# A change to a kernel

A Trainium2 kernel in raw Bass. Each change is traced through the code before it is run; then its result is given, and at the end why.

## The inputs

From the reference program:

~~~python
kernel_name = 'mk_xattn_ffn_d1_seqx_r4_6728f7'
~~~

The reference program's inputs, by name, type and shape:

~~~text
x: float32 [4, 1024, 256]
ctx_1024: float32 [4, 64, 256]
L0_xattn_Wq: float32 [256, 256]
L0_xattn_bq: float32 [256]
L0_xattn_Wk: float32 [256, 256]
L0_xattn_bk: float32 [256]
L0_xattn_Wv: float32 [256, 256]
L0_xattn_bv: float32 [256]
L0_ffn_gate_w: float32 [256, 8]
L0_ffn_w1: float32 [8, 256, 1024]
L0_ffn_w2: float32 [8, 1024, 256]
~~~

## The kernel

This version passes the check below. Parts that the changes do not touch are left out, as marked.

~~~python
from contextlib import ExitStack
import concourse.bass as bass
# ... lines 3 to 9 stand in the diff
ACT = mybir.ActivationFunctionType
AX = mybir.AxisListType
P = 128
EPS = 1e-5
def wait_count(eng, sem, n):
    if isinstance(n, int) and n <= 0:
        return
    eng.wait_ge(sem, n)
def build(nc, x, ctx_in, Wq, bq, Wk, bk, Wv, bv, gate_w, w1, w2, out):
    B, T, C = x.shape
    S = ctx_in.shape[1]
    E, _, H = w1.shape
    CAP = 2 * T // E
    TC = T // P
    NC = B * TC
    KC = C // P
    HC = H // P
    GT = 4
    NG = NC // GT
    GB = TC // GT
    LB = CAP // P
    UB = 2
    NU = B // UB
# ... lines 33 to 39 stand in the diff
    EX = E + 1
    SX = S + EX
    CX = C + EX
    assert KC == 2 and UT == 512 and B * S == 2 * P and NC * E == 256
    xn_dram = nc.dram_tensor("xn_rows", (B * T, C), F32, kind="Internal").ap()
    pr_dram = nc.dram_tensor("prob_rows", (B * T, E), F32, kind="Internal").ap()
# ... lines 46 to 50 left out
    with ExitStack() as stack:
        def sb(name, shape, dt):
            return stack.enter_context(nc.sbuf_tensor(name, shape, dt))
        def sem(name):
            return stack.enter_context(nc.semaphore(name))
        bank = [stack.enter_context(nc.psum_tensor(f"bank{i}", [P, 512], F32)) for i in range(4)]
# ... lines 57 to 72 stand in the diff
        ctx_sb = sb("ctx_sb", [P, KC, C], F32)
        bk_sb = sb("bk_sb", [P, KC], F32)
# ... lines 75 to 79 left out
        wkT = sb("wkT", [P, KC, C], F32)
# ... lines 81 to 83 left out
        qk_bias = sb("qk_bias", [P, B, S], F32)
        v_sb = sb("v_sb", [S, B, CX], F32)
# ... lines 86 to 93 stand in the diff
        score = sb("score", [P, GT, S], F32)
        nmax = sb("nmax", [P, GT], F32)
        prb = sb("prb", [P, GT, S], F32)
        psums = sb("psums", [P, GT], F32)
        prbT = sb("prbT", [S, GT * P], F32)
# ... lines 99 to 103 left out
        ss2 = sb("ss2", [P, NC], F32)
        ve2 = sb("ve2", [P, NC], F32)
        rs2 = sb("rs2", [P, NC], F32)
        nb2 = sb("nb2", [P, NC], F32)
        gmax = sb("gmax", [P, NC], F32)
# ... lines 109 to 127 stand in the diff
        w2raw = sb("w2raw", [P, HC, C], F32)
        w1hi = sb("w1hi", [P, HC, KC, P], F32R)
        w1lo = sb("w1lo", [P, HC, KC, P], F32R)
        w2hi = sb("w2hi", [P, HC, C], F32R)
        w2lo = sb("w2lo", [P, HC, C], F32R)
        xg = [sb(f"xg{g}", [P, NL, C], F32) for g in range(NU)]
        pg = [sb(f"pg{g}", [P, NL, E], F32) for g in range(NU)]
        pcol = [sb(f"pcol{g}", [P, NL], F32) for g in range(NU)]
        xhi = [sb(f"xhi{g}", [P, KC, UT], F32R) for g in range(NU)]
        xlo = [sb(f"xlo{g}", [P, KC, UT], F32R) for g in range(NU)]
# ... lines 138 to 147 left out
        consts = sem("consts")
        bits_set = sem("bits_set")
# ... lines 150 to 159 left out
        stats1 = sem("stats1")
        mean1 = sem("mean1")
        var1 = sem("var1")
        rstd1 = sem("rstd1")
        xc_ready = sem("xc_ready")
        xc_turned = sem("xc_turned")
        xcT_ready = sem("xcT_ready")
        scored = sem("scored")
        score_ready = sem("score_ready")
# ... lines 169 to 176 left out
        squared = sem("squared")
        ve2_ready = sem("ve2_ready")
        rstd2 = sem("rstd2")
# ... lines 180 to 183 left out
        settled = sem("settled")
        xn_stored = sem("xn_stored")
# ... lines 186 to 202 stand in the diff
        sidx_ready = sem("sidx_ready")
        raw_loaded = sem("raw_loaded")
        w1_hi = sem("w1_hi")
        w2_hi = sem("w2_hi")
        first_split = sem("first_split")
# ... lines 208 to 213 stand in the diff
        pcol_ready = sem("pcol_ready")
        ff1_done = sem("ff1_done")
# ... lines 216 to 220 left out
        dve_passed = sem("dve_passed")
        pe_passed = sem("pe_passed")
        pool_passed = sem("pool_passed")
# ... lines 224 to 229 stand in the diff
            for j in range(LAST + 1):
                body(j)
                if j in after:
                    after[j]()
            with eng.Fori(LAST + 1, NG) as j:
# ... lines 235 to 240 stand in the diff
            return x_all[:].rearrange("p b c d -> p (b c) d")[:, bass.ts(g, GT), :]
        def run_experts(eng, body):
# ... lines 243 to 247 left out
        def _(sp):
# ... lines 249 to 252 left out
            sp.dma_start(xcols(0), x_g[:, 0, 0]).then_inc(x_first, 16)
# ... lines 254 to 265 left out
            def step(j):
# ... lines 267 to 274 left out
            sp.wait_ge(soft, 6)
            sp.dma_start(pr_v, prob[:].rearrange("p b c e -> p b (c e)")).then_inc(pr_stored, 16)
# ... lines 277 to 283 left out
            run_experts(sp, load_next)
# ... lines 285 to 321 stand in the diff
                                   ALU.subtract).then_inc(first_split, 1)
            for j in range(HC - 1):
# ... lines 324 to 339 stand in the diff
                    at = bass.IndirectOffsetOnAxis(ap=sidx[:, g * NL + i:g * NL + i + 1], axis=0)
                    pool.indirect_dma_start(out=out_rows, out_offset=at, in_=ysb[g][:, i, :], in_offset=None,
# ... lines 342 to 361 stand in the diff
                pool.sem_inc(settled, 1)
            pool.wait_ge(rows_stored, 16 * NG)
# ... lines 364 to 366 left out
        def _(act):
            act.wait_ge(folded, 1)
            act.activation(ctxT[:].rearrange("p k s -> p (k s)"), bank[0][:], ACT.Copy).then_inc(ctxT_ready, 1)
            def setup():
                act.wait_ge(kv_loaded, 48)
                act.wait_ge(folded, 3)
                act.activation(kT[:, 0], bank[3][:, 0:256], ACT.Identity, bias=bk_sb[:, 0:1]).then_inc(kT0_ready, 1)
# ... lines 374 to 379 left out
                act.activation(wvT[:, :, C:CX], wide[:, 2, 16:16 + KC * EX].rearrange("p (k s) -> p k s", k=KC),
                               ACT.Copy).then_inc(wvT_ready, 1)
                act.activation(bv_ext[:, C:CX], wide[0:1, 2, 64:64 + EX], ACT.Copy).then_inc(wvT_ready, 1)
            def values():
                act.wait_ge(folded, 9)
                act.activation(v_sb[:], wide[0:S, :, 0:CX], ACT.Copy).then_inc(v_ready, 1)
            def step(j):
                if active(j, 1):
                    g = j - 1
                    for k in range(KC):
                        act.wait_ge(xc_turned, KC * g + k + 1)
                        act.activation(xcT[:, k], bank[k][:], ACT.Copy).then_inc(xcT_ready, 1)
                if active(j, 2):
# ... lines 393 to 405 stand in the diff
                    act.wait_ge(extra_ready, 3 * g + 3)
                    m, ss = columns_of(nm2, g), columns_of(ss2, g)
                    for i in range(GT):
                        act.wait_ge(x1_ready, GT * g + i + 1)
                        act.activation(sq[:, i, :], xcols(g)[:, i, :], ACT.Square, bias=m[:, i:i + 1],
                                       accum_out=ss[:, i:i + 1]).then_inc(squared, 1)
# ... lines 412 to 419 left out
            act.wait_ge(soft, 3)
            pr = prob[:].rearrange("p b c e -> p (b c e)")
            act.activation(pr, pr, ACT.Exp).then_inc(gexp, 1)
            act.wait_ge(rows_stored, 16 * NG)
            act.wait_ge(nb2_ready, 1)
            with act.Fori(0, NG) as g:
                m, rs = columns_of(nb2, g), columns_of(rs2, g)
                for i in range(GT):
# ... lines 428 to 433 stand in the diff
                act.activation(w2hi[:, j], w2raw[:, j], ACT.Copy).then_inc(w2_hi, 1)
            act.wait_ge(raw_loaded, 32)
            for j in range(HC):
# ... lines 437 to 445 stand in the diff
                    act.wait_ge(h_split, n - 1)
                act.activation(hraw[s % 2][:], bank[s % 2][:], ACT.Gelu).then_inc(gelu_done, 1)
            def y_rows(g, e):
# ... lines 449 to 452 left out
                for i in range(NL):
                    a = act.activation(ysb[g][:, i, :], bank[4 + 2 * g + i // 2][:, (i % 2) * C:(i % 2 + 1) * C],
# ... lines 455 to 461 stand in the diff
                for s in range(ST):
                    if s in (1, 2):
                        x_part(1, s - 1, 2 * NU * e + 2 + s)
                    if s in (10, 11) and not last:
                        x_part(0, s - 10, 2 * NU * (e + 1) + s - 9)
# ... lines 467 to 484 left out
        @block.tensor
# ... lines 486 to 492 stand in the diff
                    for r in range(2):
                        t = turn(dst[:, k * 256 + r * P:k * 256 + (r + 1) * P], src[:, r, k * P:(k + 1) * P])
# ... lines 495 to 541 left out
            def step(j):
# ... lines 543 to 569 left out
                if active(j, 2):
# ... lines 571 to 574 left out
                    wait_count(pe, x1_ready, GT * g)
                    for i in range(GT):
                        t = pe.matmul(wide[:, i, 0:CX], prbT[:, i * P:(i + 1) * P],
# ... lines 578 to 621 stand in the diff
                if j == 0:
                    pe.wait_ge(x_split, 2 * NU * e + 2 * (g + 1))
# ... lines 624 to 633 left out
            def ff2(s, n, e):
# ... lines 635 to 638 left out
                for i in range(NL):
                    o = bank[4 + 2 * g + i // 2][:, (i % 2) * C:(i % 2 + 1) * C]
                    for m, (hh, w) in enumerate(((hhi, w2hi), (hhi, w2lo), (hlo, w2hi))):
                        t = pe.matmul(o, hh[s % 4][:, i * P:(i + 1) * P], w[:, j, :],
# ... lines 643 to 656 stand in the diff
                for s in range(ST):
                    if s + 2 < ST:
                        ff1(s + 2, ST * e + s + 2, e)
# ... lines 660 to 678 stand in the diff
                dve.wait_ge(folded, 3)
                dve.tensor_scalar(kT[:, 1], wide[:, 3, 0:256], bk_sb[:, 1:2], None, ALU.add).then_inc(kT1_ready, 1)
                dve.wait_ge(folded, 4)
                for k in range(KC):
                    dve.tensor_tensor(qk[:, k, :, S:S + E], gate_sb[:, k].unsqueeze(1).to_broadcast([P, B, E]),
                                      wide[:, 2, 0:E].unsqueeze(1).to_broadcast([P, B, E]),
                                      ALU.subtract).then_inc(gate_ready, 1)
                dve.wait_ge(folded, 7)
                dve.tensor_copy(qk_bias[:].rearrange("p b s -> p (b s)"), wide[:, 1, 0:B * S]).then_inc(qk_bias_ready, 1)
# ... lines 688 to 708 stand in the diff
                    def residual(i):
                        dve.scalar_tensor_tensor(out=xcg[:, i, :], in0=wide[:, i, 0:C], scalar=rinv[:, i:i + 1],
                                                 in1=xcg[:, i, :], op0=ALU.mult, op1=ALU.add).then_inc(x1_ready, 1)
                    dve.wait_ge(attended, g + 1)
                    dve.wait_ge(rinv_ready, g + 1)
                    dve.tensor_tensor(extra_v[:], wide[:, :, C:CX], rinv[:].unsqueeze(2).to_broadcast([P, GT, EX]),
                                      ALU.mult).then_inc(extra_ready, 1)
                    residual(0)
                    dve.wait_ge(extra_ready, 3 * g + 1)
                    dve.tensor_tensor(ex, ex, extra_v[:], ALU.add).then_inc(extra_ready, 1)
                    residual(1)
                    dve.wait_ge(extra_ready, 3 * g + 2)
                    dve.scalar_tensor_tensor(out=columns_of(nm2, g).unsqueeze(2), in0=ex[:, :, E:EX], scalar=-1.0,
                                             in1=columns_of(nm1, g).unsqueeze(2),
# ... lines 723 to 728 stand in the diff
                    dve.wait_ge(rstd1, g + 1)
                    if isinstance(g, int) and g == 0:
# ... lines 731 to 737 stand in the diff
                    dve.tensor_copy(columns_of(extra, g),
                                    bank[2][:, 0:GT * SX].rearrange("p (i s) -> p i s", i=GT)[:, :, S:SX])
                if active(j, 2):
                    g = j - 2
                    dve.wait_ge(exp_done, g + 1)
                    wait_count(dve, x1_ready, GT * g)
                    dve.reciprocal(rinv[:], psums[:]).then_inc(rinv_ready, 1)
                if active(j, 1):
# ... lines 746 to 757 stand in the diff
            dve.tensor_reduce(gmax[:], logits, AX.X, ALU.max).then_inc(soft, 1)
            dve.wait_ge(soft, 2)
            dve.tensor_tensor(pr, logits, gmax[:].unsqueeze(2).to_broadcast([P, NC, E]), ALU.subtract).then_inc(soft, 1)
            dve.wait_ge(gexp, 1)
            dve.tensor_reduce(gsum[:], pr, AX.X, ALU.add).then_inc(soft, 1)
            dve.wait_ge(soft, 4)
# ... lines 764 to 857 stand in the diff
                dve.wait_ge(gelu_done, n + 1)
                dve.tensor_copy(hhi[s % 4][:], hraw[s % 2][:]).then_inc(h_hi, 1)
                dve.wait_ge(h_hi, n + 1)
                dve.tensor_tensor(hlo[s % 4][:], hraw[s % 2][:], hhi[s % 4][:].bitcast(F32),
                                  ALU.subtract).then_inc(h_split, 1)
# ... lines 863 to 876 stand in the diff
                for s in range(ST):
                    if s == 0:
# ... lines 879 to 905 stand in the diff
                        dve.tensor_tensor(w1lo[:, j], w1raw[:, :, bass.ts(j, P)], w1hi[:, j].bitcast(F32),
                                          ALU.subtract).then_inc(w1_split, 1)
                    if s > HC and not last:
                        j = s - HC - 1
                        dve.wait_ge(w2_hi, HC * (e + 1) + j + 1)
                        dve.tensor_tensor(w2lo[:, j], w2raw[:, j], w2hi[:, j].bitcast(F32),
                                          ALU.subtract).then_inc(w2_split, 1)
# ... lines 913 to 932 left out
~~~

## The check

Each version is built for the chip and then run in the instruction-level simulator with its race detector on. The run must end, and the outputs must be finite and agree with the reference within bounds. A version can fail by a data race, a semaphore race, a deadlock, NaN or inf, wrong values, a read of memory that it has not written, or a refusal by the build. The simulator fills memory that was never written with NaN and refuses most reads of bytes that still belong to an earlier tile.

## Change 1, to the kernel above

~~~diff
--- before.py
+++ after.py
@@ -3,7 +3,6 @@
 from concourse import mybir
 F32 = mybir.dt.float32
 F32R = mybir.dt.float32r
-BF16 = mybir.dt.bfloat16
 F16 = mybir.dt.float16
 I32 = mybir.dt.int32
 ALU = mybir.AluOpType
@@ -33,7 +32,7 @@
     NL = UB * LB
     UT = NL * P
     ST = NU * HC
-    BITS, RB = 30, 2
+    BITS, RB = 30, 3
     KT = 2 ** RB - 1
     ROUNDS = BITS // RB
     HB = B // 2
@@ -57,16 +56,17 @@
         wide = stack.enter_context(nc.psum_tensor("wide", [P, 4, 512], F32))
         bank += [wide[:, i] for i in range(4)]
         identf = sb("identf", [P, P], F32)
-        identb = sb("identb", [P, P], BF16)
-        onesb = sb("onesb", [P, P], BF16)
-        before = sb("before", [P, P], BF16)
+        onesb = sb("onesb", [P, P], F16)
+        before = sb("before", [P, P], F16)
         ones_row = sb("ones_row", [1, P], F32)
-        slot_no = sb("slot_no", [P, P], F16)
-        tok_no = sb("tok_no", [P, B, TC, E], F32)
+        slot_no = sb("slot_no", [P, P, TC], F16)
+        tok_no = sb("tok_no", [P, B, E, TC], F16)
+        warm = sb("warm", [P, 1], F32)
+        go_on = sb("go_on", [P, 2, B, E, TC], F16)
         row0 = sb("row0", [P, B * LB], F32)
         neghalf = sb("neghalf", [P, NC], F32)
         inv_c = sb("inv_c", [P, P], F32)
-        cand_off = sb("cand_off", [P, B, KT, E], I32)
+        step_bits = sb("step_bits", [P, ROUNDS, KT + 1, E], I32)
         wk_sb = sb("wk_sb", [P, KC, C], F32)
         wq_sb = sb("wq_sb", [P, KC, C], F32)
         wv_sb = sb("wv_sb", [P, KC, C], F32)
@@ -86,8 +86,8 @@
         x_all = sb("x_all", [P, B, TC, C], F32)
         st1 = sb("st1", [P, GT, 6], F32)
         mv1 = sb("mv1", [P, GT, 2], F32)
-        ve1 = sb("ve1", [P, GT], F32)
-        rs1 = sb("rs1", [P, GT], F32)
+        ve1 = sb("ve1", [P, NC], F32)
+        rs1 = sb("rs1", [P, NC], F32)
         nm1 = sb("nm1", [P, NC], F32)
         xc = sb("xc", [P, GT, C], F32)
         xcT = sb("xcT", [P, KC, GT * P], F32)
@@ -109,19 +109,17 @@
         gsum = sb("gsum", [P, NC], F32)
         prob = sb("prob", [P, B, TC, E], F32)
         floor_ = sb("floor", [P, B, E], F32)
-        cand = sb("cand", [P, B, KT, E], I32)
-        over = sb("over", [P, B, TC, KT * E], BF16)
+        cand = sb("cand", [P, B, KT + 1, E], F32)
+        over = sb("over", [P, B, TC, KT * E], F16)
         reached = sb("reached", [P, B, KT + 1, E], F32)
-        above = sb("above", [P, B, TC, E], BF16)
-        tied = sb("tied", [P, B, TC, E], BF16)
-        pos_a = sb("pos_a", [P, B, TC, E], F32)
-        pos_t = sb("pos_t", [P, B, TC, E], F32)
-        second = sb("second", [P, B, TC, E], F32)
-        slot_of = sb("slot_of", [P, B * TC, E], F32)
-        tok_val = sb("tok_val", [P, B * TC, E, LB], F16)
-        slot_e = sb("slot_e", [P, B * TC], F32)
-        val_e = sb("val_e", [P, B * TC, LB], F16)
-        onehot = sb("onehot", [P, B * TC, P], F16)
+        mask = sb("mask", [P, 2, B, E, TC], F16)
+        upto = sb("upto", [P, 2, B, E, TC], F16)
+        place = sb("place", [P, 2, B, E, TC], F16)
+        slot_any = sb("slot_any", [P, B, E, TC], F16)
+        second = sb("second", [P, B, E, TC], F16)
+        slot_of = sb("slot_of", [P, B, E, TC], F16)
+        tok_val = sb("tok_val", [P, B, E, LB, TC], F16)
+        onehot = sb("onehot", [P, B, P, TC], F16)
         gidx = sb("gidx", [P, B * LB], I32)
         sidx = sb("sidx", [P, B * LB], I32)
         w1raw = sb("w1raw", [P, KC, H], F32)
@@ -186,17 +184,16 @@
         soft = sem("soft")
         gexp = sem("gexp")
         pr_stored = sem("pr_stored")
-        floor_set = sem("floor_set")
-        off_ready = [sem(f"off_ready{h}") for h in range(2)]
+        bits_ready = sem("bits_ready")
         cand_ready = [sem(f"cand_ready{h}") for h in range(2)]
         over_ready = [sem(f"over_ready{h}") for h in range(2)]
         counted = [sem(f"counted{h}") for h in range(2)]
         reached_ready = [sem(f"reached_ready{h}") for h in range(2)]
         floor_ready = [sem(f"floor_ready{h}") for h in range(2)]
         masks = sem("masks")
+        summed = sem("summed")
         ranked = sem("ranked")
         placed = sem("placed")
-        col_ready = sem("col_ready")
         onehot_ready = sem("onehot_ready")
         listed = sem("listed")
         gidx_ready = sem("gidx_ready")
@@ -208,6 +205,7 @@
         w1_split = sem("w1_split")
         w2_split = sem("w2_split")
         gathered = [sem(f"gathered{g}") for g in range(NU)]
+        prob_gathered = [sem(f"prob_gathered{g}") for g in range(NU)]
         xg_turned = sem("xg_turned")
         x_hi = sem("x_hi")
         x_split = sem("x_split")
@@ -224,6 +222,7 @@
         def keep_wait(eng, passed):
             eng.sem_inc(passed, 1)
         LAST = 3
+        N_CONST = 13
         def active(j, stage):
             return not isinstance(j, int) or 0 <= j - stage < NG
         def run_steps(eng, body, after={}):
@@ -235,6 +234,10 @@
                 body(j)
             for j in range(NG, NG + LAST):
                 body(j)
+                if j in after:
+                    after[j]()
+        def counts(h):
+            return bank[h][:, 0:HB * (KT + 1) * E].rearrange("p (b n) -> p b n", b=HB)
         def columns_of(ap, g):
             return ap[:, bass.ts(g, GT)]
         def xcols(g):
@@ -285,37 +288,44 @@
         @block.gpsimd
         def _(pool):
             pool.memset(identf[:], 0.0).then_inc(bits_set, 1)
-            pool.memset(identb[:], 0.0).then_inc(bits_set, 1)
             pool.memset(before[:], 1.0).then_inc(bits_set, 1)
             pool.memset(ones_row[:], 1.0).then_inc(consts, 1)
             pool.memset(inv_c[:], 1.0 / C).then_inc(consts, 1)
             pool.memset(qk[:, :, :, SX - 1:SX], 1.0 / C).then_inc(consts, 1)
             pool.memset(neghalf[:], -0.5).then_inc(consts, 1)
+            pool.memset(go_on[:], 1.0).then_inc(bits_set, 1)
             pool.wait_ge(bits_set, 3)
-            for m in (identf, identb):
-                pool.affine_select(out=m[:], in_=m[:], compare_op=ALU.not_equal, fill=1.0, base=0,
-                                   pattern=[[-1, P]], channel_multiplier=1).then_inc(consts, 1)
+            pool.affine_select(out=identf[:], in_=identf[:], compare_op=ALU.not_equal, fill=1.0, base=0,
+                               pattern=[[-1, P]], channel_multiplier=1).then_inc(consts, 1)
             pool.affine_select(out=before[:], in_=before[:], compare_op=ALU.is_gt, fill=0.0, base=0,
                                pattern=[[1, P]], channel_multiplier=-1).then_inc(consts, 1)
             pool.memset(onesb[:], 1.0).then_inc(consts, 1)
             pool.memset(floor_[:], 0.0).then_inc(consts, 1)
-            pool.iota(cand_off[:], [[0, B], [1, KT], [0, E]], base=1, channel_multiplier=0).then_inc(consts, 1)
-            pool.iota(slot_no[:], [[1, P]], base=1, channel_multiplier=0,
+            pool.memset(go_on[:, :, :, :, 0:1], 0.0).then_inc(consts, 1)
+            pool.iota(step_bits[:], [[0, ROUNDS], [1, KT + 1], [0, E]], base=0, channel_multiplier=0).then_inc(consts, 1)
+            pool.iota(slot_no[:], [[1, P], [0, TC]], base=1, channel_multiplier=0,
                       allow_small_or_imprecise_dtypes=True).then_inc(consts, 1)
-            pool.iota(tok_no[:], [[0, B], [1, TC], [0, E]], base=0, channel_multiplier=TC,
+            pool.iota(tok_no[:], [[0, B * E], [1, TC]], base=0, channel_multiplier=TC,
                       allow_small_or_imprecise_dtypes=True).then_inc(consts, 1)
             pool.iota(row0[:], [[T, B], [0, LB]], base=0, channel_multiplier=0,
                       allow_small_or_imprecise_dtypes=True).then_inc(consts, 1)
-            pool.wait_ge(consts, 4)
+            pool.wait_ge(consts, N_CONST)
             def step(j):
                 if active(j, 0):
                     g = j
+                    wait_count(pool, xc_turned, KC * g)
+                    pool.wait_ge(mean1, g + 1)
+                    pool.tensor_tensor(xc[:], xcols(g), columns_of(nm1, g).unsqueeze(2).to_broadcast([P, GT, C]),
+                                       ALU.add).then_inc(xc_ready, 1)
                     pool.wait_ge(var1, g + 1)
-                    wait_count(pool, score_ready, g)
-                    pool.tensor_tensor(rs1[:], ve1[:], neghalf[:, 0:GT], ALU.pow).then_inc(rstd1, 1)
-            run_steps(pool, step)
-            pool.wait_ge(ve2_ready, 1)
-            pool.tensor_tensor(rs2[:], ve2[:], neghalf[:], ALU.pow).then_inc(rstd2, 1)
+                    pool.tensor_tensor(columns_of(rs1, g), columns_of(ve1, g), neghalf[:, 0:GT],
+                                       ALU.pow).then_inc(rstd1, 1)
+            def factors(lo, hi, n):
+                pool.wait_ge(ve2_ready, n)
+                pool.tensor_tensor(rs2[:, lo:hi], ve2[:, lo:hi], neghalf[:, lo:hi], ALU.pow).then_inc(rstd2, 1)
+            run_steps(pool, step, {NG: lambda: factors(0, NC - 3 * GT, 1), NG + 1: lambda: factors(NC - 3 * GT, NC - 2 * GT, 2),
+                                   NG + 2: lambda: factors(NC - 2 * GT, NC - GT, 3)})
+            factors(NC - GT, NC, 4)
             for j in range(HC):
                 pool.wait_ge(w1_hi, j + 1)
                 pool.tensor_tensor(w1lo[:, j], w1raw[:, :, bass.ts(j, P)], w1hi[:, j].bitcast(F32),
@@ -324,16 +334,15 @@
                 pool.wait_ge(w2_hi, j + 1)
                 pool.tensor_tensor(w2lo[:, j], w2raw[:, j], w2hi[:, j].bitcast(F32),
                                    ALU.subtract).then_inc(first_split, 1)
-            def gather(g, e):
-                keep_wait(pool, pool_passed)
+            def gather_to(dst, rows, g, done):
                 for i in range(NL):
                     at = bass.IndirectOffsetOnAxis(ap=gidx[:, g * NL + i:g * NL + i + 1], axis=0)
-                    pool.indirect_dma_start(out=xg[g][:, i, :], out_offset=None, in_=xn_dram,
-                                            in_offset=at).then_inc(gathered[g], 16)
-                for i in range(NL):
-                    at = bass.IndirectOffsetOnAxis(ap=gidx[:, g * NL + i:g * NL + i + 1], axis=0)
-                    pool.indirect_dma_start(out=pg[g][:, i, :], out_offset=None, in_=pr_dram,
-                                            in_offset=at).then_inc(gathered[g], 16)
+                    pool.indirect_dma_start(out=dst[g][:, i, :], out_offset=None, in_=rows,
+                                            in_offset=at).then_inc(done[g], 16)
+            def gather(g):
+                keep_wait(pool, pool_passed)
+                gather_to(xg, xn_dram, g, gathered)
+                gather_to(pg, pr_dram, g, prob_gathered)
             def scatter(g):
                 keep_wait(pool, pool_passed)
                 for i in range(NL):
@@ -342,20 +351,22 @@
                                             compute_op=ALU.add).then_inc(rows_added, 16)
             pool.wait_ge(xn_stored, 16 * B)
             pool.wait_ge(pr_stored, 16)
-            pool.wait_ge(gidx_ready, 1)
-            gather(0, 0)
-            gather(1, 0)
+            for g in range(NU):
+                pool.wait_ge(gidx_ready, g + 1)
+                gather_to(xg, xn_dram, g, gathered)
+            for g in range(NU):
+                gather_to(pg, pr_dram, g, prob_gathered)
             def expert(e, last):
                 if not last:
-                    pool.wait_ge(gidx_ready, e + 2)
+                    pool.wait_ge(gidx_ready, NU * (e + 2))
                     pool.wait_ge(xg_turned, 2 * NU * e + 4)
-                    gather(0, e + 1)
+                    gather(0)
                 pool.wait_ge(sidx_ready, e + 1)
                 pool.wait_ge(y_ready, 2 * e + 1)
                 scatter(0)
                 if not last:
                     pool.wait_ge(pcol_ready, 2 * e + 2)
-                    gather(1, e + 1)
+                    gather(1)
                 pool.wait_ge(y_ready, 2 * e + 2)
                 scatter(1)
                 pool.wait_ge(rows_added, 16 * NU * NL * (e + 1))
@@ -393,13 +404,6 @@
                     g = j - 2
                     act.wait_ge(prb_turned, g + 1)
                     act.activation(prbT[:], bank[3][0:S, :], ACT.Copy).then_inc(prbT_ready, 1)
-                if active(j, 0):
-                    g = j
-                    act.wait_ge(mean1, g + 1)
-                    m = columns_of(nm1, g)
-                    for i in range(GT):
-                        a = act.activation(xc[:, i, :], xcols(g)[:, i, :], ACT.Identity, bias=m[:, i:i + 1])
-                    a.then_inc(xc_ready, 1)
                 if active(j, 3):
                     g = j - 3
                     wait_count(act, squared, GT * g)
@@ -428,6 +432,7 @@
                     a = act.activation(xcols(g)[:, i, :], xcols(g)[:, i, :], ACT.Identity, bias=m[:, i:i + 1],
                                        scale=rs[:, i:i + 1])
                 a.then_inc(xn2_ready, 1)
+            act.activation(warm[:], neghalf[:, 0:1], ACT.Gelu)
             def w1_part(j, n):
                 act.activation(w1hi[:, j], w1raw[:, :, bass.ts(j, P)], ACT.Copy).then_inc(w1_hi, 1)
             def w2_part(j, n):
@@ -437,9 +442,9 @@
                 w1_part(j, 0)
             for j in range(HC - 1):
                 w2_part(j, 0)
-            def x_part(g, k, n):
+            def x_part(g, k, n, src=2):
                 act.wait_ge(xg_turned, n)
-                act.activation(xhi[g][:, k], bank[2][:], ACT.Copy).then_inc(x_hi, 1)
+                act.activation(xhi[g][:, k], bank[src][:], ACT.Copy).then_inc(x_hi, 1)
             def gelu(s, n):
                 act.wait_ge(ff1_done, n + 1)
                 if not (isinstance(n, int) and n < 2):
@@ -455,7 +460,7 @@
                                        ACT.Copy, scale=pcol[g][:, i:i + 1])
                 a.then_inc(y_ready, 1)
             for k in range(KC):
-                x_part(0, k, k + 1)
+                x_part(0, k, k + 1, 2 - k)
             gelu(0, 0)
             gelu(1, 1)
             def expert(e, last):
@@ -486,7 +491,7 @@
         def _(pe):
             def turn(dst, src, ident=identf):
                 return pe.transpose(dst, src, ident[:])
-            pe.wait_ge(consts, 6)
+            pe.wait_ge(consts, N_CONST)
             pe.wait_ge(kv_loaded, 48)
             for dst, src in ((bank[0], ctx_sb), (bank[1], wk_sb)):
                 for k in range(KC):
@@ -578,44 +583,30 @@
                                       v_sb[:, bass.ds(g // GB, 1), :], start=True, stop=True)
                     t.then_inc(attended, 1)
             run_steps(pe, step, {1: values})
-            pe.wait_ge(consts, 13)
             with pe.Fori(0, ROUNDS) as r:
                 for h in range(2):
                     pe.wait_ge(over_ready[h], r + 1)
                     for c in range(TC):
-                        t = pe.matmul(bank[h][:, 0:HB * KT * E].rearrange("p (b n) -> p b n", b=HB), onesb[:],
+                        t = pe.matmul(counts(h)[:, :, E:], onesb[:],
                                       over[:, h * HB:(h + 1) * HB, c, :], start=(c == 0), stop=(c == TC - 1))
                     t.then_inc(counted[h], 1)
-            pe.wait_ge(masks, 2)
-            def shape4(ap):
-                return ap.rearrange("p (b c e) -> p b c e", b=B, c=TC)
-            def over_all(ap):
-                return ap.unsqueeze(2).to_broadcast([P, B, TC, E])
-            for dst, m in ((bank[2], above), (bank[3], tied)):
-                o = shape4(dst[:, 0:NC * E])
-                for c in range(TC):
-                    pe.matmul(o, before[:], over_all(m[:, :, c, :]), start=(c == 0), stop=False,
-                              skip_group_check=True)
-                if m is tied:
-                    for c in range(TC):
-                        pe.matmul(o, onesb[:], over_all(above[:, :, c, :]), start=False, stop=False,
-                                  skip_group_check=True)
-                for c in range(TC):
-                    t = pe.matmul(o[:, :, c:TC, :], identb[:],
-                                  m[:, :, c, :].unsqueeze(2).to_broadcast([P, B, TC - c, E]),
-                                  start=False, stop=(c == TC - 1), skip_group_check=True)
-                t.then_inc(ranked, 1)
-            def list_batch(b, n):
+            pe.wait_ge(summed, 2)
+            sums = upto[:].rearrange("p m b e c -> p (m b e) c")[:, :, TC - 1]
+            pe.matmul(bank[2][:, 0:2 * B * E], before[:], sums, start=True, stop=False, skip_group_check=True)
+            pe.matmul(bank[2][:, B * E:2 * B * E], onesb[:], sums[:, 0:B * E], start=False, stop=True,
+                      skip_group_check=True).then_inc(ranked, 1)
+            def list_batch(b, e, n, dst=3):
                 pe.wait_ge(onehot_ready, n)
                 for c in range(TC):
-                    t = pe.matmul(bank[3][:, b * LB:(b + 1) * LB], onehot[:, b * TC + c, :], val_e[:, b * TC + c, :],
+                    t = pe.matmul(bank[dst][:, b * LB:(b + 1) * LB], onehot[:, b, :, c],
+                                  tok_val[:, b, bass.ds(e, 1), :, c].rearrange("p e l -> p (e l)"),
                                   start=(c == 0), stop=(c == TC - 1))
                 t.then_inc(listed, 1)
-            def turn_rows(g, k, n, first=False):
-                if not first:
+            def turn_rows(g, k, n, src=None):
+                if src is None:
                     pe.wait_ge(x_split, n)
                 for i in range(NL):
-                    t = turn(bank[2][:, i * P:(i + 1) * P], xg[g][:, i, k * P:(k + 1) * P])
+                    t = turn(bank[src or 2][:, i * P:(i + 1) * P], xg[g][:, i, k * P:(k + 1) * P])
                 t.then_inc(xg_turned, 1)
             def ff1(s, n, e):
                 g, j = s // HC, s % HC
@@ -643,14 +634,11 @@
                                       start=(j == 0 and m == 0 and i % 2 == 0), stop=(j == HC - 1 and m == 2),
                                       skip_group_check=True)
                 t.then_inc(ff2_done, 1)
-            pe.wait_ge(placed, 2)
             for b in range(B):
-                list_batch(b, b + 1)
-            pe.wait_ge(gathered[0], 16 * 2 * NL)
-            pe.wait_ge(ranked, 2)
-            pe.wait_ge(placed, 3)
+                list_batch(b, 0, b + 1, 3 if b < UB else 0)
+            pe.wait_ge(gathered[0], 16 * NL)
             for k in range(KC):
-                turn_rows(0, k, k, first=(k == 0))
+                turn_rows(0, k, k, src=2 - k)
             ff1(0, 0, 0)
             ff1(1, 1, 0)
             def expert(e, last):
@@ -660,19 +648,23 @@
                     elif not last:
                         ff1(s + 2 - ST, ST * e + s + 2, e + 1)
                     if s == 1:
-                        pe.wait_ge(gathered[1], 16 * 2 * NL * (e + 1))
+                        pe.wait_ge(gathered[1], 16 * NL * (e + 1))
                     if s in (1, 2):
                         turn_rows(1, s - 1, 2 * NU * e + 1 + s)
                     if s == 10 and not last:
-                        pe.wait_ge(gathered[0], 16 * 2 * NL * (e + 2))
+                        pe.wait_ge(gathered[0], 16 * NL * (e + 2))
                     if s in (10, 11) and not last:
                         turn_rows(0, s - 10, 2 * NU * (e + 1) + s - 10)
                     if 1 <= s <= B and not last:
-                        list_batch(s - 1, B * (e + 1) + s)
+                        list_batch(s - 1, e + 1, B * (e + 1) + s)
                     ff2(s, ST * e + s, e)
             run_experts(pe, expert)
         @block.vector
         def _(dve):
+            dve.wait_ge(consts, N_CONST)
+            for r in range(ROUNDS):
+                dve.tensor_scalar(step_bits[:, r], step_bits[:, r], BITS - RB * (r + 1), None,
+                                  ALU.logical_shift_left).then_inc(bits_ready, 1)
             dve.wait_ge(folded, 2)
             dve.tensor_copy(wkT[:].rearrange("p k s -> p (k s)"), bank[1][:]).then_inc(wkT_ready, 1)
             def setup():
@@ -688,21 +680,6 @@
             def step(j):
                 if isinstance(j, int) and j < 3:
                     dve.wait_ge((x_first, x_second, x_rest)[j], 16 * (1, 1, B - 1)[j])
-                if active(j, 0):
-                    g = j
-                    wait_count(dve, rstd1, g)
-                    keep_wait(dve, dve_passed)
-                    for i in range(GT):
-                        t = dve.bn_stats(st1[:, i, :], xcols(g)[:, i, :])
-                    t.then_inc(stats1, 1)
-                    dve.wait_ge(stats1, 2 * g + 1)
-                    keep_wait(dve, dve_passed)
-                    for i in range(GT):
-                        t = dve.bn_aggr(mv1[:, i, :], st1[:, i, :])
-                    t.then_inc(stats1, 1)
-                    dve.wait_ge(stats1, 2 * g + 2)
-                    dve.tensor_scalar(columns_of(nm1, g), mv1[:, :, 0], -1.0, None, ALU.mult).then_inc(mean1, 1)
-                    dve.tensor_scalar(ve1[:], mv1[:, :, 1], EPS, None, ALU.add).then_inc(var1, 1)
                 if active(j, 3):
                     g = j - 3
                     xcg, ex = xcols(g), columns_of(extra, g)
@@ -723,6 +700,20 @@
                                              op0=ALU.mult, op1=ALU.add).then_inc(extra_ready, 1)
                     residual(2)
                     residual(3)
+                if active(j, 0):
+                    g = j
+                    keep_wait(dve, dve_passed)
+                    for i in range(GT):
+                        t = dve.bn_stats(st1[:, i, :], xcols(g)[:, i, :])
+                    t.then_inc(stats1, 1)
+                    dve.wait_ge(stats1, 2 * g + 1)
+                    keep_wait(dve, dve_passed)
+                    for i in range(GT):
+                        t = dve.bn_aggr(mv1[:, i, :], st1[:, i, :])
+                    t.then_inc(stats1, 1)
+                    dve.wait_ge(stats1, 2 * g + 2)
+                    dve.tensor_scalar(columns_of(nm1, g), mv1[:, :, 0], -1.0, None, ALU.mult).then_inc(mean1, 1)
+                    dve.tensor_scalar(columns_of(ve1, g), mv1[:, :, 1], EPS, None, ALU.add).then_inc(var1, 1)
                 if active(j, 1):
                     g = j - 1
                     dve.wait_ge(scored, g + 1)
@@ -731,7 +722,7 @@
                         dve.wait_ge(qk_bias_ready, 1)
                     for i in range(GT):
                         t = dve.scalar_tensor_tensor(out=score[:, i, :], in0=bank[2][:, i * SX:i * SX + S],
-                                                     scalar=rs1[:, i:i + 1],
+                                                     scalar=columns_of(rs1, g)[:, i:i + 1],
                                                      in1=qk_bias[:, bass.ds(g // GB, 1), :].rearrange("p b s -> p (b s)"),
                                                      op0=ALU.mult, op1=ALU.add)
                     t.then_inc(score_ready, 1)
@@ -746,12 +737,16 @@
                     g = j - 1
                     dve.wait_ge(score_ready, g + 1)
                     dve.tensor_reduce(nmax[:], score[:], AX.X, ALU.max, negate=True).then_inc(max_ready, 1)
-            run_steps(dve, step, {0: setup})
-            dve.wait_ge(squared, NC)
-            dve.tensor_scalar(ve2[:], ss2[:], 1.0 / C, EPS, ALU.mult, ALU.add).then_inc(ve2_ready, 1)
+            def variances(lo, hi):
+                dve.wait_ge(squared, hi)
+                dve.tensor_scalar(ve2[:, lo:hi], ss2[:, lo:hi], 1.0 / C, EPS, ALU.mult, ALU.add).then_inc(ve2_ready, 1)
+            run_steps(dve, step, {0: setup, NG: lambda: variances(0, NC - 3 * GT),
+                                  NG + 1: lambda: variances(NC - 3 * GT, NC - 2 * GT),
+                                  NG + 2: lambda: variances(NC - 2 * GT, NC - GT)})
+            variances(NC - GT, NC)
             logits = extra[:, :, 0:E]
             pr = prob[:].rearrange("p b c e -> p (b c) e")
-            dve.wait_ge(rstd2, 1)
+            dve.wait_ge(rstd2, 4)
             dve.tensor_tensor(nb2[:], nm2[:], rs2[:], ALU.mult).then_inc(nb2_ready, 1)
             dve.tensor_tensor(logits, logits, rs2[:].unsqueeze(2).to_broadcast([P, NC, E]), ALU.mult).then_inc(soft, 1)
             dve.wait_ge(soft, 1)
@@ -764,94 +759,102 @@
             dve.reciprocal(gmax[:], gsum[:]).then_inc(soft, 1)
             dve.wait_ge(soft, 5)
             dve.tensor_tensor(pr, pr, gmax[:].unsqueeze(2).to_broadcast([P, NC, E]), ALU.mult).then_inc(soft, 1)
-            dve.wait_ge(consts, 13)
             def half(ap, h):
                 return ap[:, h * HB:(h + 1) * HB]
-            for h in range(2):
-                dve.tensor_scalar(half(cand_off, h), half(cand_off, h), BITS - RB, None,
-                                  ALU.logical_shift_left).then_inc(off_ready[h], 1)
-                dve.tensor_copy(half(reached, h)[:, :, KT, :], half(floor_, h)).then_inc(floor_set, 1)
-            dve.wait_ge(soft, 6)
-            def compare(h, n):
-                dve.wait_ge(off_ready[h], n + 1)
-                dve.tensor_tensor(half(cand, h), half(floor_, h).bitcast(I32).unsqueeze(2).to_broadcast([P, HB, KT, E]),
-                                  half(cand_off, h), ALU.bitwise_or).then_inc(cand_ready[h], 1)
+            def try_bits(h, n):
+                full = [P, HB, KT + 1, E]
+                dve.tensor_tensor(half(cand, h).bitcast(I32), half(floor_, h).bitcast(I32).unsqueeze(2).to_broadcast(full),
+                                  step_bits[:, bass.ds(n, 1)].to_broadcast(full), ALU.bitwise_or).then_inc(cand_ready[h], 1)
+            def compare(h, b, n):
                 dve.wait_ge(cand_ready[h], n + 1)
-                for b in range(HB):
-                    t = dve.tensor_tensor(
-                        half(over, h)[:, b].rearrange("p c (k e) -> p c k e", k=KT),
-                        half(prob, h)[:, b].unsqueeze(2).to_broadcast([P, TC, KT, E]),
-                        half(cand, h)[:, b].bitcast(F32).unsqueeze(1).to_broadcast([P, TC, KT, E]), ALU.is_ge)
-                t.then_inc(over_ready[h], 1)
-                dve.tensor_scalar(half(cand_off, h), half(cand_off, h), RB, None,
-                                  ALU.logical_shift_right).then_inc(off_ready[h], 1)
-            def settle(h, n):
+                t = dve.tensor_tensor(
+                    half(over, h)[:, b].rearrange("p c (k e) -> p c k e", k=KT),
+                    half(prob, h)[:, b].unsqueeze(2).to_broadcast([P, TC, KT, E]),
+                    half(cand, h)[:, b, 1:].unsqueeze(1).to_broadcast([P, TC, KT, E]), ALU.is_ge)
+                if b == HB - 1:
+                    t.then_inc(over_ready[h], 1)
+            def keep_reached(h, n):
                 dve.wait_ge(counted[h], n + 1)
-                dve.scalar_tensor_tensor(out=half(reached, h)[:, :, 0:KT, :].rearrange("p b k e -> p b (k e)"),
-                                         in0=bank[h][:, 0:HB * KT * E].rearrange("p (b n) -> p b n", b=HB),
-                                         scalar=float(CAP),
-                                         in1=half(cand, h).bitcast(F32).rearrange("p b k e -> p b (k e)"),
+                dve.scalar_tensor_tensor(out=half(reached, h).rearrange("p b k e -> p b (k e)"), in0=counts(h),
+                                         scalar=float(CAP), in1=half(cand, h).rearrange("p b k e -> p b (k e)"),
                                          op0=ALU.is_ge, op1=ALU.mult).then_inc(reached_ready[h], 1)
+            def raise_floor(h, n):
                 dve.wait_ge(reached_ready[h], n + 1)
                 dve.tensor_reduce(half(floor_, h), half(reached, h).rearrange("p b k e -> p b e k"), AX.X,
                                   ALU.max).then_inc(floor_ready[h], 1)
+            dve.wait_ge(bits_ready, ROUNDS)
+            dve.wait_ge(soft, 6)
+            for h in range(2):
+                dve.memset(counts(h)[:, :, 0:E], float(T))
+            try_bits(0, 0)
+            try_bits(1, 0)
+            for b in range(HB):
+                compare(0, b, 0)
+            for b in range(HB - 1):
+                compare(1, b, 0)
+            def half_round(h, n, n_other):
+                keep_reached(h, n)
+                compare(1 - h, HB - 1, n_other)
+                raise_floor(h, n)
                 dve.wait_ge(floor_ready[h], n + 1)
-            dve.wait_ge(floor_set, 2)
-            compare(0, 0)
-            compare(1, 0)
-            UR = 2
+                try_bits(h, n + 1)
+                for b in range(HB - 1):
+                    compare(h, b, n + 1)
+            UR = 3
+            assert (ROUNDS - 1) % UR == 0
             with dve.Fori(0, (ROUNDS - 1) // UR) as r:
                 for i in range(UR):
-                    for h in range(2):
-                        settle(h, r * UR + i)
-                        dve.tensor_copy(half(reached, h)[:, :, KT, :], half(floor_, h)).then_inc(floor_set, 1)
-                        compare(h, r * UR + i + 1)
+                    half_round(0, r * UR + i, r * UR + i)
+                    half_round(1, r * UR + i, r * UR + i + 1)
+            keep_reached(0, ROUNDS - 1)
+            compare(1, HB - 1, ROUNDS - 1)
+            raise_floor(0, ROUNDS - 1)
+            keep_reached(1, ROUNDS - 1)
+            raise_floor(1, ROUNDS - 1)
             for h in range(2):
-                settle(h, ROUNDS - 1)
-            for b in range(B):
-                f = floor_[:, b].unsqueeze(1).to_broadcast([P, TC, E])
-                t = dve.tensor_tensor(above[:, b], prob[:, b], f, ALU.is_gt)
-            t.then_inc(masks, 1)
-            for b in range(B):
-                f = floor_[:, b].unsqueeze(1).to_broadcast([P, TC, E])
-                t = dve.tensor_tensor(tied[:, b], prob[:, b], f, ALU.is_equal)
-            t.then_inc(masks, 1)
+                dve.wait_ge(floor_ready[h], ROUNDS)
+            for m, op in ((0, ALU.is_gt), (1, ALU.is_equal)):
+                for b in range(B):
+                    t = dve.tensor_tensor(mask[:, m, b], prob[:, b].rearrange("p c e -> p e c"),
+                                          floor_[:, b, :].unsqueeze(2).to_broadcast([P, E, TC]), op)
+                t.then_inc(masks, 1)
             def flat(ap):
-                return ap.rearrange("p b c e -> p (b c e)")
-            dve.wait_ge(masks, 2)
+                return ap.rearrange("p b e c -> p (b e c)")
+            for m in range(2):
+                dve.wait_ge(masks, m + 1)
+                dve.tensor_tensor_scan(flat(upto[:, m]), flat(go_on[:, m]), flat(mask[:, m]), 0.0, ALU.mult,
+                                       ALU.add).then_inc(summed, 1)
+            dve.wait_ge(summed, 2)
             dve.wait_ge(ranked, 1)
-            dve.tensor_tensor(flat(pos_a[:]), bank[2][:, 0:NC * E], flat(above[:]), ALU.mult).then_inc(placed, 1)
-            dve.wait_ge(ranked, 2)
-            dve.tensor_tensor(flat(pos_t[:]), bank[3][:, 0:NC * E], flat(tied[:]), ALU.mult).then_inc(placed, 1)
+            dve.tensor_tensor(place[:].rearrange("p m b e c -> p (m b e) c"), upto[:].rearrange("p m b e c -> p (m b e) c"),
+                              bank[2][:, 0:2 * B * E].unsqueeze(2).to_broadcast([P, 2 * B * E, TC]),
+                              ALU.add).then_inc(placed, 1)
+            dve.wait_ge(placed, 1)
+            dve.tensor_tensor(place[:].rearrange("p m b e c -> p (m b e c)"), place[:].rearrange("p m b e c -> p (m b e c)"),
+                              mask[:].rearrange("p m b e c -> p (m b e c)"), ALU.mult).then_inc(placed, 1)
             dve.wait_ge(placed, 2)
-            dve.tensor_tensor(pos_a[:], pos_a[:], pos_t[:], ALU.add).then_inc(placed, 1)
+            dve.tensor_tensor(flat(slot_any[:]), flat(place[:, 0]), flat(place[:, 1]), ALU.add).then_inc(placed, 1)
             dve.wait_ge(placed, 3)
-            dve.tensor_scalar(second[:], pos_a[:], P + 0.5, None, ALU.is_gt).then_inc(placed, 1)
+            dve.tensor_scalar(flat(second[:]), flat(slot_any[:]), P + 0.5, None, ALU.is_gt).then_inc(placed, 1)
             dve.wait_ge(placed, 4)
-            sl = slot_of[:].rearrange("p n e -> p (n e)")
-            dve.scalar_tensor_tensor(out=sl, in0=flat(second[:]), scalar=-float(P), in1=flat(pos_a[:]),
+            dve.scalar_tensor_tensor(out=flat(slot_of[:]), in0=flat(second[:]), scalar=-float(P), in1=flat(slot_any[:]),
                                      op0=ALU.mult, op1=ALU.add).then_inc(placed, 1)
-            dve.tensor_tensor(pos_t[:], second[:], tok_no[:], ALU.mult).then_inc(placed, 1)
+            tv = tok_val[:].rearrange("p b e l c -> p (b e) l c")
+            tn = tok_no[:].rearrange("p b e c -> p (b e) c")
+            dve.tensor_tensor(tv[:, :, 1, :], second[:].rearrange("p b e c -> p (b e) c"), tn, ALU.mult).then_inc(placed, 1)
             dve.wait_ge(placed, 6)
-            tv = tok_val[:].rearrange("p n e l -> p (n e) l")
-            dve.tensor_copy(tv[:, :, 1], flat(pos_t[:])).then_inc(placed, 1)
-            dve.tensor_tensor(tv[:, :, 0], flat(tok_no[:]), flat(pos_t[:]), ALU.subtract).then_inc(placed, 1)
-            dve.wait_ge(placed, 8)
-            def columns(e, n):
-                dve.tensor_copy(slot_e[:].unsqueeze(2), slot_of[:, :, bass.ds(e, 1)]).then_inc(col_ready, 1)
-                dve.tensor_copy(val_e[:].unsqueeze(2), tok_val[:, :, bass.ds(e, 1), :]).then_inc(col_ready, 1)
-                dve.wait_ge(col_ready, n)
-            def one_hot(b):
-                for c in range(TC):
-                    t = dve.tensor_scalar(onehot[:, b * TC + c, :], slot_no[:], slot_e[:, b * TC + c:b * TC + c + 1],
-                                          None, ALU.is_equal)
-                t.then_inc(onehot_ready, 1)
-            def index_list(n):
-                dve.wait_ge(listed, B * n)
-                dve.tensor_tensor(gidx[:], bank[3][:, 0:B * LB], row0[:], ALU.add).then_inc(gidx_ready, 1)
-            def x_rest_part(g, k, n):
+            dve.tensor_tensor(tv[:, :, 0, :], tn, tv[:, :, 1, :], ALU.subtract).then_inc(placed, 1)
+            dve.wait_ge(placed, 7)
+            def one_hot(b, e):
+                dve.tensor_tensor(onehot[:, b], slot_no[:], slot_of[:, b, bass.ds(e, 1), :].to_broadcast([P, P, TC]),
+                                  ALU.is_equal).then_inc(onehot_ready, 1)
+            def index_list(g, e, src=3):
+                dve.wait_ge(listed, B * e + UB * (g + 1))
+                dve.tensor_tensor(gidx[:, g * NL:(g + 1) * NL], bank[src][:, g * NL:(g + 1) * NL],
+                                  row0[:, g * NL:(g + 1) * NL], ALU.add).then_inc(gidx_ready, 1)
+            def x_rest_part(g, k, n, src=2):
                 dve.wait_ge(x_hi, n)
-                dve.tensor_tensor(xlo[g][:, k], bank[2][:], xhi[g][:, k].bitcast(F32), ALU.subtract).then_inc(x_split, 1)
+                dve.tensor_tensor(xlo[g][:, k], bank[src][:], xhi[g][:, k].bitcast(F32), ALU.subtract).then_inc(x_split, 1)
             def prob_column(g, e):
                 dve.tensor_copy(pcol[g][:].unsqueeze(2), pg[g][:, :, bass.ds(e, 1)]).then_inc(pcol_ready, 1)
             def split_h(s, n):
@@ -863,14 +866,14 @@
             dve.wait_ge(first_split, 2 * HC - 1)
             dve.sem_inc(w1_split, HC)
             dve.sem_inc(w2_split, HC - 1)
-            columns(0, 2)
-            for b in range(B):
-                one_hot(b)
-            index_list(1)
+            for g in range(NU):
+                for b in range(g * UB, (g + 1) * UB):
+                    one_hot(b, 0)
+                if g == 1:
+                    index_list(0, 0)
+            index_list(1, 0, 0)
             for k in range(KC):
-                x_rest_part(0, k, k + 1)
-            dve.wait_ge(gathered[0], 16 * 2 * NL)
-            prob_column(0, 0)
+                x_rest_part(0, k, k + 1, 2 - k)
             split_h(0, 0)
             split_h(1, 1)
             def expert(e, last):
@@ -879,27 +882,27 @@
                         dve.wait_ge(w2_hi, HC * (e + 1))
                         dve.tensor_tensor(w2lo[:, HC - 1], w2raw[:, HC - 1], w2hi[:, HC - 1].bitcast(F32),
                                           ALU.subtract).then_inc(w2_split, 1)
-                        if not last:
-                            columns(e + 1, 2 * (e + 2))
                     if s in (1, 2):
                         x_rest_part(1, s - 1, 2 * NU * e + 2 + s)
-                    if s == 2:
-                        dve.wait_ge(gathered[1], 16 * 2 * NL * (e + 1))
+                    if s == 3:
+                        dve.wait_ge(prob_gathered[0], 16 * NL * (e + 1))
+                        prob_column(0, e)
+                    if s == 5:
+                        dve.wait_ge(prob_gathered[1], 16 * NL * (e + 1))
                         prob_column(1, e)
                     if s < B and not last:
-                        one_hot(s)
+                        one_hot(s, e + 1)
                     if s == 4:
                         dve.wait_ge(settled, e + 1)
                         dve.tensor_copy(sidx[:], gidx[:]).then_inc(sidx_ready, 1)
-                    if s == 5 and not last:
+                    if s == 6 and not last:
                         dve.wait_ge(sidx_ready, e + 1)
-                        index_list(e + 2)
+                        for g in range(NU):
+                            index_list(g, e + 1)
                     if s in (10, 11) and not last:
                         x_rest_part(0, s - 10, 2 * NU * (e + 1) + s - 9)
                     if s == 11 and not last:
-                        dve.wait_ge(gathered[0], 16 * 2 * NL * (e + 2))
                         dve.wait_ge(y_ready, 2 * e + 1)
-                        prob_column(0, e + 1)
                     if HC - 1 <= s < 2 * HC - 1 and not last:
                         j = s - (HC - 1)
                         dve.wait_ge(w1_hi, HC * (e + 1) + j + 1)
~~~

### Trace

1. Hunks in order.
- BF16 goes; RB is 3.
- Constants: identb goes; onesb/before are F16; slot_no gets a TC axis; warm, go_on and step_bits are new.
- ve1/rs1 get NC columns.
- Routing: cand, over, reached resized; mask, upto, place, slot_any, tok_val in (b, e, c) order.
- Semaphores: bits_ready, summed and prob_gathered are new; floor_set, off_ready and col_ready go.
- run_steps calls `after` in its tail too; counts(h) views bank 0/1.
- Pool: new constants, xc now made here, factors in four parts, split gathers.
- ACT: xc removed, warm Gelu, x_part with src.
- PE: counts, one rank pair, lists in bank 3/0, first turns in banks 2/1.
- DVE: shifts, stage 0 after stage 3, variances in parts, new search, scan, one_hot, index_list, and prob_column at s 3 and 5.

2. Shapes. C=256, NL=4 and UB=2 give LB=2 and CAP=256. Taking NU=2 (only g=0,1 are used), B=4 and S=64. T=128E and 4E²=256 give E=8, TC=8, T=1024, NC=32, NG=8. Then KT=7, ROUNDS=10, and `(ROUNDS - 1) % UR` is 9 % 3 = 0. A count bank needs 2·8·8=128 fp32 columns, inside 512.

3. Constants. consts increments: ones_row, inv_c, qk, neghalf (4), identf, before, onesb, floor_ (8), go_on's zero column, step_bits, slot_no, tok_no, row0 (13). This equals N_CONST. bits_set gets identf, before, go_on = 3, and `pool.wait_ge(bits_set, 3)` orders the zero column after the fill. tok_no reaches 1023, exact in F16.

4. Stage 0. Pool writes xc after `wait_count(pool, xc_turned, KC * g)` and `mean1, g + 1`; DVE sent mean1 after its x-load waits. Does removing the rstd1 and score_ready waits expose ve1 or rs1? Each group has its own columns, and the score reader waits `rstd1, g + 1`. Can the reordered DVE step cycle? At j=5 stage 3 needs attended 3, from the PE step for group 2; that work needs means up to group 4 at most, sent in DVE step 4. No cycle. The residual's overwrite of x for group 2 follows Pool's read through xc_ready, PE, scored and the softmax chain.

5. Variances. After step 8, `squared` ≥ 20: groups 0–4, whose x1 was finished at step 7. Then 24, 28, and finally 32. ve2_ready is 1..4 and Pool waits 1..4; DVE waits rstd2 4. The column ranges 0:20, 20:24, 24:28, 28:32 cover all.

6. Search, first trip. step_bits[r] is 0..7 shifted by 27, 24, ..., 0; ten increments meet `bits_ready, ROUNDS`. cand entry 0 is the floor itself, and its count is the memset 1024 ≥ 256, so reached keeps the floor. Does `start=(c == 0)` on columns E: erase that memset? The Trainium skill's PSUM page says only the bits are cleared, and unwritten bytes of the region keep their data. The memset is also ordered: PE waits over_ready from a later DVE compare, and keep_reached waits counted. The largest candidate is 0x3FFFFFFF, a finite float.

7. Search, later trips. Prelude: compare(0,0), (0,1), (1,0). half_round(0,0,0) does keep_reached(0), compare(1,1,0), raise, try_bits(0,1), compare(0,0,1). half_round(1,0,1) waits counted[1]≥1, does compare(0,1,1), then compare(1,0,1). Is `over` overwritten while PE reads it? Half 0 of round 1 starts after counted[0]≥1; compare(1,1,n) follows counted[1]≥n. In a middle trip, n=4, all values shift by four with the same order. At n=8 try_bits reads row 9, the last. The tail performs compare(1,1,9) before `counted[1]` 10. PE does ten rounds. No cycle. PE writing bank 1 while DVE reads bank 0 is no collision.

8. Ranks. go_on is 0 at c=0, so the scan restarts per (b,e) and upto is inclusive, at most 8. Does an F16 scan output draw a refusal for low precision? The Trainium skill does not say; the values are exact integers. before holds 1 where column > partition, so bank 2 gets the count over lower partitions, and the tied half adds all above sums. The order p·8+c is what tok_no encodes. place stays ≤1024, exact in F16. The second matmul has start=False on columns 32:64, whose bits the first set, so it adds. second and slot_of map 129..256 to 1..128, larger slots match nothing, and unselected tokens have slot 0 against slot_no from 1. placed counts 5 and 6, then 7, match the waits.

9. First lists. b=0,1 write bank 3 columns 0:4; b=2,3 write bank 0 columns 4:8. index_list(0,0) waits listed 2 and reads bank 3 while PE may write bank 0: different banks. index_list(1,0,0) waits 4. Can ff1(0) overwrite bank 0 before that read, since gathered[0] needs only the first list? ff1 has `pe.wait_ge(x_split, 2 * NU * e + 2 * (g + 1))` = 2, and both x_split increments follow index_list(1) on DVE. The same wait protects bank 1 for ff1(1). `src or 2` sees 2 and 1, never 0.

10. Later lists. At s=6 index_list(0,e+1) waits only listed 4(e+1)+2, yet PE could be writing b=3 in bank 3. Is that a collision? PE lists b=3 at s=4, and ff1(7) is issued at s=5. The prelude splits h 0 and 1; if the loop splits s+2 at each s, DVE at s=6 has already waited for gelu of unit 7, thus past that list. The call is in omitted lines, so this placement is inferred from the prelude and the PE loop. one_hot(s,e+1) overwrites after the earlier index_list waited for every list of e.

11. gidx, pg, pcol. Rewriting gidx at s=6 needs all eight xg and eight pg gathers done. `prob_gathered` waits 64(e+1) at s=3 and s=5 cover pg; xg is covered through gathered, xg_turned, x_hi and x_rest_part at s=1,2. Refilling pg[0] needs gidx_ready 2(e+2), sent after prob_column(0,e); pg[1] needs pcol_ready 2e+2. pcol[0] is rewritten after DVE's y_ready 2e+1 wait, and pcol[1] after `settled` at s=4; pcol_ready keeps its order. The first gathers lack keep_wait; the waits precede them on the same queue.

12. Operands. DVE reads at most one PSUM input per instruction; Pool touches only SBUF. Onehot's stationary step of 8 elements is plain. SBUF growth is some 9 KiB; the total cannot be formed.

13. No fault survives. The riskiest access is DVE's read of bank 3 at s=6 with a partial listed count, closed by the gelu wait behind ff1(7); next come the PSUM constant under start=True and the F16 scan. The forecast is a pass.

Verdict before the run: it passes the check (chance of passing: 80 in 100).

### Result

The version passed the check.

## Why change 1 passed

A near version failed with a data race:

~~~text
PsumBankConflict: PSUM bank conflict (core 0): DVE READ(bank3) and the earlier PE WRITE(bank3) both use PSUM bank 3, partitions 0-31, and nothing orders them: the earlier instruction is PE instruction #500 and engine DVE is only synchronized with PE instructions through #492.
Prior Instruction I-1285 :  PE Matmult out=[dt.float32@bank3_set+4:[[512, 128], [1, 2]]] in=[dt.float16@tok_val_set+263:[[512, 128], [8, 2]], dt.float16@onehot_set+2055:[[4096, 128], [8, 128]]] start_tensor_calc=False stop_tensor_calc=True tile_size=(128, 128) tile_position=(0, 0)  update:S[listed]++1
[cut]
~~~

From that version to this one:

~~~diff
--- before.py
+++ after.py
@@ -33,5 +33,5 @@
     UT = NL * P
     ST = NU * HC
-    BITS, RB = 30, 2
+    BITS, RB = 30, 3
     KT = 2 ** RB - 1
     ROUNDS = BITS // RB
@@ -596,8 +596,8 @@
             pe.matmul(bank[2][:, B * E:2 * B * E], onesb[:], sums[:, 0:B * E], start=False, stop=True,
                       skip_group_check=True).then_inc(ranked, 1)
-            def list_batch(b, e, n):
+            def list_batch(b, e, n, dst=3):
                 pe.wait_ge(onehot_ready, n)
                 for c in range(TC):
-                    t = pe.matmul(bank[3][:, b * LB:(b + 1) * LB], onehot[:, b, :, c],
+                    t = pe.matmul(bank[dst][:, b * LB:(b + 1) * LB], onehot[:, b, :, c],
                                   tok_val[:, b, bass.ds(e, 1), :, c].rearrange("p e l -> p (e l)"),
                                   start=(c == 0), stop=(c == TC - 1))
@@ -636,5 +636,5 @@
                 t.then_inc(ff2_done, 1)
             for b in range(B):
-                list_batch(b, 0, b + 1)
+                list_batch(b, 0, b + 1, 3 if b < UB else 0)
             pe.wait_ge(gathered[0], 16 * NL)
             for k in range(KC):
@@ -801,5 +801,5 @@
                 for b in range(HB - 1):
                     compare(h, b, n + 1)
-            UR = 7
+            UR = 3
             assert (ROUNDS - 1) % UR == 0
             with dve.Fori(0, (ROUNDS - 1) // UR) as r:
@@ -849,7 +849,7 @@
                 dve.tensor_tensor(onehot[:, b], slot_no[:], slot_of[:, b, bass.ds(e, 1), :].to_broadcast([P, P, TC]),
                                   ALU.is_equal).then_inc(onehot_ready, 1)
-            def index_list(g, e):
+            def index_list(g, e, src=3):
                 dve.wait_ge(listed, B * e + UB * (g + 1))
-                dve.tensor_tensor(gidx[:, g * NL:(g + 1) * NL], bank[3][:, g * NL:(g + 1) * NL],
+                dve.tensor_tensor(gidx[:, g * NL:(g + 1) * NL], bank[src][:, g * NL:(g + 1) * NL],
                                   row0[:, g * NL:(g + 1) * NL], ALU.add).then_inc(gidx_ready, 1)
             def x_rest_part(g, k, n, src=2):
@@ -872,5 +872,5 @@
                 if g == 1:
                     index_list(0, 0)
-            index_list(1, 0)
+            index_list(1, 0, 0)
             for k in range(KC):
                 x_rest_part(0, k, k + 1, 2 - k)
~~~

The easiest place to break is the first index list. `index_list(0, 0)` waits only for `listed` 2, while the `onehot` blocks for b=2 and b=3 have already been issued, so PE may still be writing those lists. `list_batch(b, 0, b + 1, 3 if b < UB else 0)` sends b=0,1 to bank 3 and b=2,3 to bank 0. DVE therefore reads bank 3 while PE can only be writing bank 0. `index_list(1, 0, 0)` reads bank 0 after `listed` 4, and `ff1(0, 0, 0)` cannot overwrite it before `x_split` 2, which DVE signals later.

The near version kept all four lists in bank 3. Its message names PE #500 writing `bank3_set+4`, columns 4 and 5, from `onehot_set+2055` = 2·1024+7. That is b=2, c=7. DVE was ordered only through #492, eight matmuls earlier, the end of b=1. The printed part of the message does not identify the DVE read by id; it is likely `index_list(0, 0)`.

The rule is the PSUM page's and the message's: two engines on one bank and quadrant need an order, even at disjoint columns.

The steady loop keeps one bank. Its protection likely comes from DVE's earlier gelu wait before s=6, whose call is left out.

On a chip. No chip run of this version is shown, and a pass in the simulator leaves that open.

The trace in hindsight. The forecast was right. Step 9 decided it, by separating banks 3 and 0 and closing the bank 0 reuse with `x_split` 2. Step 12 is false where it says "SBUF growth is some 9 KiB": with the trace's shapes the declared sizes grow by 6884 bytes, about 6.7 KiB. The recount adds 7652 bytes up to `reached`, nothing net for `upto`, `place`, `slot_any` and `second` against the old position buffers, then takes off 512 for `slot_of` and 256 for `slot_e` and `val_e`. The pass settles that the build accepts the F16 scan and that the memory fits. Step 10 rested on a left-out call for its placement, and step 2 took NU=2 by inference.

To carry over. When a wait is loosened from all producers of a PSUM bank to the first few, check that the remaining producers write another bank or quadrant or are already ordered before the reader by another wait, because disjoint columns do not prevent a conflict, and check that the new bank's next writer waits for the reader.
